# A change to a kernel

A Trainium2 kernel in raw Bass. Each change is traced through the code before it is run; then its result is given, and at the end why.

## The inputs

From the reference program:

~~~python
kernel_name = 'mk_macaron_d1_jaxref_r4_3ccc56'
~~~

The reference program's inputs, by name, type and shape:

~~~text
L0_attn_x: float32 [8, 512, 256]
L0_attn_wq_w: float32 [256, 256]
L0_attn_wk_w: float32 [256, 256]
L0_attn_wv_w: float32 [256, 256]
L0_attn_q_norm_w: float32 [256]
L0_attn_k_norm_w: float32 [256]
L0_attn_alpha_w: float32 [1, 16384]
L0_attn_theta_w: float32 [1, 16384]
L0_attn_eta_w: float32 [1, 16384]
L0_attn_mem_w0: float32 [512, 256]
L0_attn_mem_w1: float32 [256, 512]
L0_attn_mem_ln_w: float32 [256]
L0_ffn_router_w: float32 [256, 8]
L0_ffn_router_b: float32 [8]
L0_ffn_sw1: float32 [256, 512]
L0_ffn_sb1: float32 [512]
L0_ffn_sw2: float32 [512, 256]
L0_ffn_sb2: float32 [256]
L0_ffn_rw1: float32 [8, 256, 512]
L0_ffn_rb1: float32 [8, 512]
L0_ffn_rw2: float32 [8, 512, 256]
L0_ffn_rb2: float32 [8, 256]
~~~

## The kernel

This version passes the check below. Parts that the changes do not touch are left out, as marked.

~~~python
# ... lines 1 to 5 stand in the diff
NM = S // CH
NT = B * CH // 128
TOK = NT * 128
I = 512
E = 8
NU = E + 1
DC, IC = D // 128, I // 128
WE = DC * I + IC * D
MEMW = IC * D + DC * I + D
# ... lines 15 to 31 stand in the diff
        self.sem, self.per = sem, per
    def at(self, occurrence, k=None):
        return occurrence * self.per + (self.per if k is None else k)
def macaron_kernel(nc, x_in, w_experts, w_attn, mem_in, consts_in, out):
    F, H = mybir.dt.float32, mybir.dt.float16
# ... lines 37 to 39 left out
    with ctx:
        def sb(name, shape, dt=F):
            return ctx.enter_context(nc.sbuf_tensor(name, shape, dt))
        def ev(name, per=1):
            return Event(ctx.enter_context(nc.semaphore(name)), per)
# ... lines 45 to 50 left out
        cst = sb("cst", [128, NC_COLS])
# ... lines 52 to 57 left out
        mem = sb("mem", [128, MEMW])
        sur = sb("sur", [128, MEMW])
        w1n = sb("w1n", [128, DC, I])
        reg_a = sb("reg_a", [128, MEMW])
        reg_b = sb("reg_b", [128, WE])
        reg_c = sb("reg_c", [128, NT, D])
        reg_d = sb("reg_d", [128, NT, D])
        reg_e = sb("reg_e", [128, NT * D])
        reg_f = sb("reg_f", [128, DC, TOK])
        kn = sb("kn", [128, NT, D])
        kv = sb("kv", [128, NT, D])
        hp = sb("hp", [128, NT, I])
        d2 = sb("d2", [128, NT, I])
# ... lines 71 to 73 left out
        lg = sb("lg", [128, 10, NT, E])
# ... lines 75 to 79 left out
        ones = cst[:, C_ONE:C_ONE + 128]
        aw = cst[:, C_AW:C_AW + 3 * D].rearrange("p (g d) -> p g d", g=3)
        knb, qnb = cst[:, C_KN:C_KN + D], cst[:, C_QN:C_QN + D]
# ... lines 83 to 101 stand in the diff
        mem_ln = mem[:, IC * D + DC * I:MEMW]
        at_sm = [0]
        def col(n):
# ... lines 105 to 115 stand in the diff
        waited = [col(1) for _ in range(5)]
        def bank(name):
            return ctx.enter_context(nc.psum_tensor(name, [128, 512], F))
# ... lines 119 to 130 stand in the diff
        ones_col = ev("shared_weight_set")
        mm1_ps = ev("hidden_in_psum", IC)
# ... lines 133 to 143 left out
        ln_lo = [ev(f"{n}_lnT_lo", DC) for n in nm]
        lg_ps, lg_v = ev("logits_in_psum"), ev("router_steps", 19)
        ex_ok = ev("router_exp")
        wt_ps, wt_ok = ev("weightsT_in_psum"), ev("weightsT_copied")
        b_ps, b_ok = ev("bias_in_psum", 2), ev("bias_added", 2)
        g_v, g_ps, g_th, g_ok = ev("gate_dots", 3), ev("gates_in_psum"), ev("gate_tanh", 2), ev("gates", 2)
# ... lines 150 to 160 stand in the diff
        bw, dy_ok = ev("backward_steps", 6), ev("dy_done", NT)
        dln_ps, dln_ok = ev("dln_in_psum"), ev("dln_copied")
        dyt_ps, dyt_ok = ev("dyT_in_psum", DC), ev("dyT_copied", DC)
        dh_ps, dz_ok = ev("dh_in_psum", NT), ev("dz_done", NT)
        dw_ps, dw_ok, dw_sq = ev("dW_in_psum", 4), ev("dW_copied", 4), ev("grad_squares", 2)
# ... lines 166 to 171 stand in the diff
        @block.sync
        def _(sp_eng):
            eng = sp_eng
            def load_x(M, src):
                eng.dma_start(xt[:, M % 2, :, :].rearrange("p j d -> p (j d)"), src)\
                   .then_inc(x_ld.sem, 16)
# ... lines 178 to 183 stand in the diff
                eng.wait_ge(w_lo.sem, w_lo.at(k - 2))
                if k < NU:
                    eng.dma_start(stage[k % 2], w_experts[:, k, :]).then_inc(stage_ld[k % 2].sem, 16)
                else:
                    eng.dma_start(stage[k % 2][:, 0:3 * DC * D], w_attn).then_inc(stage_ld[k % 2].sem, 16)
# ... lines 189 to 207 left out
            eng.wait_ge(x_st.sem, x_st.at(2 * NM - 1))
        @block.gpsimd
        def _(pool):
            pool.memset(neg_half, -0.5).then_inc(pool_c.sem, 1)
# ... lines 212 to 217 stand in the diff
                pool.tensor_tensor(var_eps[n], mv[:, n, :, 1], ln_eps, ALU.add)\
                    .then_inc(ln_ve[n].sem, 1)
                pool.wait_ge(ln_ve[n].sem, ln_ve[n].at(occ))
                pool.tensor_tensor(rstd[n], var_eps[n], neg_half, ALU.pow).then_inc(ln_rs[n].sem, 1)
            def rms_inv(ms, ms_eps, r, have, mid, done, occ):
                pool.wait_ge(have.sem, have.at(occ))
                pool.tensor_tensor(ms_eps, ms, rms_eps, ALU.add).then_inc(mid.sem, 1)
                pool.wait_ge(mid.sem, mid.at(occ))
                pool.tensor_tensor(r, ms_eps, neg_half, ALU.pow).then_inc(done.sem, 1)
            def k_rms(a):
# ... lines 228 to 242 stand in the diff
                ln_rstd(1, a)
                k_rms(a)
                y_rms(a)
            ln_rstd(0, 0)
            ln_rstd(0, 1)
# ... lines 248 to 255 stand in the diff
                ln_rstd(0, M + 1)
        @block.tensor
        def _(pe):
            def products(out_ap, pairs):
                for n, (lhs, rhs) in enumerate(pairs):
                    last = pe.matmul(out_ap, lhs, rhs, start=(n == 0), stop=(n == len(pairs) - 1))
                return last
            def guard(*waits):
                for event, value in waits:
                    pe.wait_ge(event.sem, value)
# ... lines 266 to 276 left out
            def mm2(M, e):
                u = NU * M + e
                pe.wait_ge(hid_lo.sem, hid_lo.at(u))
                for b in range(2):
                    if not (isinstance(M, int) and M == 0 and e == 0):
                        pe.wait_ge(acc_ok.sem, acc_ok.at(u - 1, b + 1))
                    for j in (2 * b, 2 * b + 1):
# ... lines 284 to 289 left out
                        last = products(ps_y[b][:, (j % 2) * D:(j % 2 + 1) * D], pairs)
                    last.then_inc(mm2_ps.sem, 1)
            def transposes(src, banks, done, occ_wait, *guards):
                guard(occ_wait, *guards)
                for c, ps in enumerate(banks):
                    for j in range(NT):
# ... lines 296 to 302 stand in the diff
                for j in range(NT):
                    t = slice(j * 128, (j + 1) * 128)
                    pairs = []
# ... lines 306 to 309 left out
                    last = products(ps_s[2][:, j * E:(j + 1) * E], pairs)
                last.then_inc(lg_ps.sem, 1)
            def weights_t(M):
                guard((lg_v, lg_v.at(M)))
                for j in range(NT):
                    last = pe.transpose(ps_s[3][0:NU, j * 128:(j + 1) * 128], wgt[:, j, :], ident)
                last.then_inc(wt_ps.sem, 1)
# ... lines 317 to 323 left out
            def gates(a, *guards):
                guard((g_v, g_v.at(a)), *guards)
                pe.matmul(ps_s[2][:, 0:NT], blk, gate_in[:, 0:NT], start=True, stop=True)
                pe.matmul(ps_s[2][:, NT:NT + 2], ones, gate_in[:, NT:NT + 2], start=True, stop=True)\
                  .then_inc(g_ps.sem, 1)
# ... lines 329 to 338 left out
            def project_kv(a, *guards):
                project(a, 0, 2 * D, lambda j: ps_s[j][:, :], *guards)
            def project_q(a, *guards):
                project(a, 2 * DC * D, D, lambda j: ps_s[j // 2][:, (j % 2) * D:(j % 2 + 1) * D], *guards)
            def k_t(a, *guards):
                transposes(kn, ps_s[2:4], kt_ps, (k_ok, k_ok.at(a)), *guards)
            def z(a, *guards):
# ... lines 346 to 353 stand in the diff
                guard((ht_ok, ht_ok.at(a)))
# ... lines 355 to 367 stand in the diff
                    t = slice(j * 128, (j + 1) * 128)
                    products(ps_s[j][:, :], [(dyt[:, c, t], w1n[:, c, :]) for c in range(DC)])\
                        .then_inc(dh_ps.sem, 1)
            def dw(a):
                guard((dz_ok, dz_ok.at(a)))
                for b in range(2):
                    for c in (2 * b, 2 * b + 1):
                        last = products(ps_s[b][:, (c % 2) * D:(c % 2 + 1) * D],
# ... lines 376 to 380 left out
                        .then_inc(dw_ps.sem, 1)
            def w1_natural(a, *guards):
# ... lines 383 to 389 stand in the diff
                guard((ln_lo[0], ln_lo[0].at(M)))
# ... lines 391 to 393 left out
                for e in range(NU):
# ... lines 395 to 401 left out
                    for step in fill.get(2 * e + 1, ()):
                        step()
# ... lines 404 to 429 stand in the diff
            guard((rw_l, rw_l.at(0)))
            router(0)
# ... lines 432 to 434 left out
            with pe.Fori(1, NM - 1) as M:
                experts(M, scan_fill(M - 1, M))
# ... lines 437 to 464 stand in the diff
                act.wait_ge(stage_ld[k % 2].sem, stage_ld[k % 2].at(k // 2))
                if k < NU:
                    copy(we_hi[:, k, :], stage[k % 2], SW).then_inc(w_hi.sem, 1)
                else:
                    copy(wa_hi[:, :], stage[k % 2][:, 0:3 * DC * D], SW).then_inc(w_hi.sem, 1)
# ... lines 470 to 487 left out
            def ln_high(n, occ):
                dst, banks = (fx_hi[:, occ % 2, :, :], ps_s[2:4]) if n == 0 else (ax_hi, ps_s[0:2])
                for c in range(DC):
                    act.wait_ge(ln_tp[n].sem, ln_tp[n].at(occ, c + 1))
                    copy(dst[:, c, :], banks[c][:, :], SX).then_inc(ln_hi[n].sem, 1)
            def router_exp(M):
                act.wait_ge(lg_v.sem, lg_v.at(M, 3))
                act.activation(lg[:, 2, :, :], lg[:, 1, :, :], ACT.Exp).then_inc(ex_ok.sem, 1)
            def weights_t(M):
                act.wait_ge(wt_ps.sem, wt_ps.at(M))
                copy(d2[0:NU, 0, :], ps_s[3][0:NU, :]).then_inc(wt_ok.sem, 1)
            def gates(a):
                act.wait_ge(g_ps.sem, g_ps.at(a))
# ... lines 501 to 510 stand in the diff
                    act.wait_ge(p_sq.sem, p_sq.at(a, j))
# ... lines 512 to 546 stand in the diff
                for j in range(NT):
                    copy(pr[:, j, :], pr[:, j, :], y_r[:, j:j + 1]).then_inc(dy_ok.sem, 1)
            def dyt_copy(a):
                act.wait_ge(dln_ps.sem, dln_ps.at(a))
                copy(grad[:, IC * D + DC * I:MEMW], ps_s[0][:, 0:D]).then_inc(dln_ok.sem, 1)
                for c in range(DC):
                    act.wait_ge(dyt_ps.sem, dyt_ps.at(a, c + 1))
                    copy(dyt[:, c, :], ps_s[2 + c][:, :]).then_inc(dyt_ok.sem, 1)
# ... lines 555 to 561 stand in the diff
                act.wait_ge(dln_ok.sem, dln_ok.at(a))
                act.activation(junk, grad[:, IC * D + DC * I:MEMW], ACT.Square, accum_out=nrm[:, 1:2])\
                   .then_inc(dw_sq.sem, 1)
# ... lines 565 to 571 stand in the diff
                    if e < NU - 1:
# ... lines 573 to 577 left out
                    for step in fill.get(2 * e + 1, ()):
                        step()
# ... lines 580 to 599 stand in the diff
                        lambda: h_t(a, False), lambda: y(a), lambda: y_norm(a)]
            act.wait_ge(c_in.sem, c_in.at(0))
            copy(rw_hi[:, :], cst[:, C_RW:C_RW + DC * E], SW).then_inc(rw_h.sem, 1)
            ln_high(0, 0)
            split_weights(0)
            router_exp(0)
# ... lines 606 to 628 stand in the diff
        def _(dve):
            def low(dst, src, hi, scale):
                return dve.scalar_tensor_tensor(dst, src, scale, hi, ALU.mult, ALU.subtract)
            def over_d(c):
                return c.unsqueeze(2).to_broadcast([128, NT, D])
            def over_tiles(row, n=D):
                return row.unsqueeze(1).to_broadcast([128, NT, n])
# ... lines 636 to 646 left out
            def accumulate(M, e):
# ... lines 648 to 654 left out
                for b in range(2):
                    dve.wait_ge(mm2_ps.sem, mm2_ps.at(u, b + 1))
                    for j in (2 * b, 2 * b + 1):
                        w = wacc[:, M % 2, j, e:e + 1] if e < E else 0.5 / (SH * SW)
                        x = xt[:, M % 2, j, :]
                        last = dve.scalar_tensor_tensor(x, ps_y[b][:, (j % 2) * D:(j % 2 + 1) * D], w, x,
# ... lines 661 to 667 stand in the diff
                for j in range(NT):
                    dve.bn_stats(stats[:, n, j, :], xt[:, occ % 2, j, :]).then_inc(ln_st[n].sem, 1)
                dve.wait_ge(ln_st[n].sem, ln_st[n].at(occ))
# ... lines 671 to 674 left out
                for j in range(NT):
                    dve.tensor_scalar(dst[:, j, :], xt[:, occ % 2, j, :], mv[:, n, j, 0:1],
                                      rstd[n][:, j:j + 1], ALU.subtract, ALU.mult).then_inc(ln_xn[n].sem, 1)
            def ln_low(n, occ):
                f_lo, f_hi = fx_lo[:, occ % 2, :, :], fx_hi[:, occ % 2, :, :]
                dst, hi, banks = (f_lo, f_hi, ps_s[2:4]) if n == 0 else (ax_lo, ax_hi, ps_s[0:2])
# ... lines 681 to 688 stand in the diff
                    dve.wait_ge(lg_v.sem, lg_v.at(M, k[0]))
                def over_e(c):
# ... lines 691 to 699 stand in the diff
                step(dve.tensor_reduce(tot, lg[:, 2, :, :], AX.X, ALU.add))
# ... lines 701 to 722 left out
            def gate_dots(a):
                k = [0]
                def step(ins):
                    k[0] += 1
                    ins.then_inc(g_v.sem, 1)
                    dve.wait_ge(g_v.sem, g_v.at(a, k[0]))
# ... lines 729 to 731 left out
                for g in range(3):
                    dst = gate_in if g == 0 else gate_dot[:, g * NT:(g + 1) * NT]
                    for j in range(NT):
                        last = dve.tensor_tensor_reduce(out=products[g][:, j, :], in0=xna[:, j, :], in1=aw[:, g, :],
                                                        scale=1.0, scalar=0.0, op0=ALU.mult, op1=ALU.add,
                                                        accum_out=dst[:, j:j + 1])
# ... lines 738 to 740 left out
            def gates(a):
                dve.wait_ge(g_th.sem, g_th.at(a))
                dve.tensor_scalar(gate[:, :], gate_tanh[:, :], 0.5, 0.5, ALU.mult, ALU.add).then_inc(g_ok.sem, 1)
                dve.wait_ge(g_ok.sem, g_ok.at(a, 1))
# ... lines 745 to 753 stand in the diff
                for j in range(NT):
                    dve.scalar_tensor_tensor(kn[:, j, :], sp[:, j, 0:D], k_r[:, j:j + 1], weight,
                                             ALU.mult, ALU.mult).then_inc(k_ok.sem, 1)
            def project_kv(a):
                project(a, 2 * D, lambda j: ps_s[j][:, :], knb, True)
                dve.wait_ge(k_ok.sem, k_ok.at(a))
                dve.scalar_tensor_tensor(kv[:, :, :], sp[:, :, D:2 * D], -0.5 / (SX * SW), kn[:, :, :],
                                         ALU.mult, ALU.add).then_inc(kv_ok.sem, 1)
            def project_q(a):
                project(a, D, lambda j: ps_s[j // 2][:, (j % 2) * D:(j % 2 + 1) * D], qnb, False)
            def z(a):
                for j in range(NT):
# ... lines 766 to 777 stand in the diff
                def step(ins):
                    k[0] += 1
                    ins.then_inc(event.sem, 1)
                    dve.wait_ge(event.sem, event.at(occ, k[0]))
                return step
            def backward_pred(a):
# ... lines 784 to 811 left out
            def dz_step(a):
                for j in range(NT):
                    dve.wait_ge(dh_ps.sem, dh_ps.at(a, j + 1))
                    dve.scalar_tensor_tensor(dz[:, j, :], d2[:, j, :], 1.0, ps_s[j][:, :], ALU.add, ALU.mult)\
                       .then_inc(dz_ok.sem, 1)
            def norm_sum(a):
                dve.wait_ge(dw_sq.sem, dw_sq.at(a))
                dve.scalar_tensor_tensor(nrm_sum, nrm[:, 1:2], 1.0 / 128, nrm[:, 0:1], ALU.mult, ALU.add)\
                   .then_inc(n_v.sem, 1)
# ... lines 821 to 848 left out
            def attn_ln(a):
# ... lines 850 to 909 stand in the diff
    import numpy as np
    import concourse.bacc as bacc
    from concourse import mybir as mb
    from concourse.bass_utils import run_bass_kernel_spmd
    def get(name):
        return np.asarray(inputs["L0_" + name])
    def by_rows(w):
        return w.reshape(-1, 128, w.shape[1]).transpose(1, 0, 2).reshape(128, -1)
    def on_all(row):
        return np.broadcast_to(row.reshape(1, -1), (128, row.size))
# ... lines 920 to 926 left out
    mem = np.concatenate([by_rows(w1.T), by_rows(w0.T), on_all(get("attn_mem_ln_w"))], 1)
    f32 = x.dtype
    p = np.arange(128)
    b1 = np.concatenate([get("ffn_rb1"), get("ffn_sb1")[None]]).reshape(NU * IC, 128).T
    b2 = np.zeros((128, D), f32)
# ... lines 932 to 940 stand in the diff
    nc = bacc.Bacc("TRN2", target_bir_lowering=False, num_devices=1)
    args = {n: nc.dram_tensor(n, a.shape, mb.dt.from_np(a.dtype), kind="ExternalInput").ap()
# ... lines 943 to 947 left out
~~~

## The check

Each version is built for the chip and then run in the instruction-level simulator with its race detector on. The run must end, and the outputs must be finite and agree with the reference within bounds. A version can fail by a data race, a semaphore race, a deadlock, NaN or inf, wrong values, a read of memory that it has not written, or a refusal by the build. The simulator fills memory that was never written with NaN and refuses most reads of bytes that still belong to an earlier tile.

## Change 1, to the kernel above

~~~diff
--- before.py
+++ after.py
@@ -1,5 +1,5 @@
 import concourse.bass as bass
-from concourse import bass_isa, mybir
+from concourse import mybir
 from contextlib import ExitStack
 B, S, D = 8, 512, 256
 CH = 64
@@ -15,17 +15,21 @@
 SX = 64.0
 SW = 64.0
 SH = 16.0
+SK = 16.0
 LN_EPS, RMS_EPS = 1e-5, 1e-6
+H_SCALE = 0.5 * SH / (SK * SW)
 GRAD = 2.0 * 0.01 / (B * CH * D)
-C_ID, C_BLK, C_ONE = 0, 128, 256
-C_AW = 384
-C_KN = C_AW + 3 * D
-C_QN = C_KN + D
-C_B1 = C_QN + D
+C_ID = 0
+C_B1 = C_ID + 128
 C_RB = C_B1 + NU * IC
 C_REV = C_RB + E
 C_RW = C_REV + E
-C_B2 = C_RW + DC * E
+C_BLK = C_RW + DC * E
+C_ONE = C_BLK + 128
+C_AW = C_ONE + 128
+C_KN = C_AW + 3 * D
+C_QN = C_KN + D
+C_B2 = C_QN + D
 NC_COLS = C_B2 + D
 class Event:
     def __init__(self, sem, per):
@@ -83,19 +87,28 @@
         rb = cst[:, C_RB:C_RB + E]
         rev = cst[:, C_REV:C_REV + E]
         b2 = cst[0:NU, C_B2:C_B2 + D]
+        def parts(region, chunks, width):
+            both = region.bitcast(H)
+            n = chunks * width
+            return tuple(both[:, k * n:(k + 1) * n].rearrange("p (c w) -> p c w", c=chunks) for k in range(2))
         stage = [reg_a[:, 0:WE], reg_b[:, :]]
         tnh = reg_a[:, 0:NT * I].rearrange("p (j i) -> p j i", j=NT)
-        ht = reg_a[:, 0:IC * TOK].rearrange("p (c t) -> p c t", c=IC)
+        ht_hi, ht_lo = parts(reg_a[:, 0:IC * TOK], IC, TOK)
         grad = reg_a
         sp = reg_b[:, :].rearrange("p (j i) -> p j i", j=NT)
         dz = sp
         xna, yn = reg_c, reg_c
-        xnf, gy = reg_d, reg_d
-        half = reg_e[:, :].bitcast(H)
-        ax_hi = half[:, 0:DC * TOK].rearrange("p (c t) -> p c t", c=DC)
-        ax_lo = half[:, DC * TOK:2 * DC * TOK].rearrange("p (c t) -> p c t", c=DC)
+        gy = reg_d
+        reg_b4 = reg_b[:, 0:NT * D].rearrange("p (j d) -> p j d", j=NT)
+        def xnf(M):
+            return reg_d if isinstance(M, int) and M < 2 else reg_b4
+        ax_hi, ax_lo = parts(reg_e[:, :], DC, TOK)
         pr = reg_e[:, :].rearrange("p (j d) -> p j d", j=NT)
-        kt, dyt = reg_f, reg_f
+        kt_hi, kt_lo = parts(reg_f[:, :, :].rearrange("p c t -> p (c t)"), DC, TOK)
+        dyt = reg_f
+        w0_hi, w0_lo = parts(d2[:, 2:4, :].rearrange("p a i -> p (a i)"), DC, I)
+        w1_hi, w1_lo = parts(reg_d[:, :, :].rearrange("p j d -> p (j d)"), IC, D)
+        tnh_q = hp
         junk = reg_f[:, 0, 0:D]
         mem_w1t = mem[:, 0:IC * D].rearrange("p (c d) -> p c d", c=IC)
         mem_w0t = mem[:, IC * D:IC * D + DC * I].rearrange("p (c i) -> p c i", c=DC)
@@ -105,11 +118,11 @@
             at_sm[0] += n
             return sm[:, at_sm[0] - n:at_sm[0]]
         var_eps, rstd = [col(NT), col(NT)], [col(NT), col(NT)]
-        neg_half, pos_half, ln_eps, rms_eps = col(NT), col(1), col(NT), col(NT)
+        neg_half, pos_half, ln_eps, rms_eps, unscale = col(NT), col(1), col(NT), col(NT), col(NT)
         gate_dot = col(3 * NT)
         gate_in, gate_tanh, gate = col(NT + 2), col(NT + 2), col(NT + 2)
         k_ms, k_ms_eps, k_r = col(NT), col(NT), col(NT)
-        y_ms, y_ms_eps, y_r = col(NT), col(NT), col(NT)
+        y_ms, y_ms_eps, y_r, y_rs = col(NT), col(NT), col(NT), col(NT)
         dot, dot_neg = col(NT), col(NT)
         nrm, nrm_sum, nrm_all, nrm_root = col(2), col(1), col(1), col(1)
         nrm_c = [col(1) for _ in range(3)]
@@ -119,12 +132,12 @@
         ps_h = [bank(f"ps_h{i}") for i in range(2)]
         ps_y = [bank(f"ps_y{i}") for i in range(2)]
         ps_s = [bank(f"ps_s{i}") for i in range(4)]
-        c_in = ev("constants_loaded", 16)
+        c_in, c_rest = ev("constants_loaded", 16), ev("more_constants_loaded", 16)
         mem_ld = ev("memory_loaded", 16)
         stage_ld = [ev(f"stage{i}_loaded", 16) for i in range(2)]
         x_ld = ev("x_loaded", 16)
         x_st = ev("x_stored", 16)
-        pool_c = ev("pool_constants", 4)
+        pool_c = ev("pool_constants", 5)
         w_hi, w_lo = ev("weights_hi"), ev("weights_lo")
         rw_h, rw_l = ev("router_weights_hi"), ev("router_weights_lo")
         nscale = ev("norm_weights_scaled")
@@ -150,11 +163,11 @@
         p_ps, p_th, p_s = ev("proj_in_psum", NT), ev("proj_tanh", NT), ev("proj_silu", NT)
         p_sq, p_ve, p_r = ev("k_mean_square", NT), ev("k_ms_eps"), ev("k_rms_inv")
         k_ok, kv_ok = ev("k_done", NT), ev("k_minus_v")
-        kt_ps, kt_ok = ev("kT_in_psum", DC), ev("kT_copied", DC)
+        kt_ps, kt_h, kt_ok = ev("kT_in_psum", DC), ev("kT_hi", DC), ev("kT_lo", DC)
         z_ps, z_th, h_ok = ev("z_in_psum", NT), ev("z_tanh", NT), ev("hidden_mem", NT)
         d2_ok = ev("silu_derivative", 2)
-        ht_ps, ht_ok = ev("hT_in_psum", IC), ev("hT_copied", IC)
-        y_ps, y_sq, y_ve, y_ri = ev("y_in_psum", 2), ev("y_mean_square", NT), ev("y_ms_eps"), ev("y_rms_inv")
+        ht_ps, ht_h, ht_ok = ev("hT_in_psum", IC), ev("hT_hi", IC), ev("hT_lo", IC)
+        y_ps, y_sq, y_ve, y_ri = ev("y_in_psum", 2), ev("y_mean_square", NT), ev("y_ms_eps"), ev("y_rms_inv", 2)
         y_n = ev("y_normalised", NT)
         pred_v = ev("memory_out", 2)
         x_att = ev("attention_added")
@@ -166,6 +179,7 @@
         n_v, n_sum, n_rt = ev("norm_partial"), ev("norm_summed"), ev("norm_root")
         clip = ev("clip_steps", 4)
         sur_ok = ev("surprise_updated")
+        mem_hi, mem_lo = ev("memory_hi", 2), ev("memory_lo", 2)
         mem_ok = ev("memory_in_place")
         w1_ps, w1_ok = ev("w1_in_psum", DC), ev("w1_copied", DC)
         block = ctx.enter_context(nc.Block())
@@ -178,6 +192,8 @@
             eng.dma_start(xt[:, 0, :, :].rearrange("p j d -> p (j d)"), x_in[:, 0, :]).then_inc(x_ld.sem, 16)
             for k in range(2):
                 eng.dma_start(stage[k], w_experts[:, k, :]).then_inc(stage_ld[k].sem, 16)
+            eng.dma_start(cst[:, C_BLK:NC_COLS], consts_in[:, C_BLK:NC_COLS]).then_inc(c_rest.sem, 16)
+            eng.dma_start(mem[:, :], mem_in).then_inc(mem_ld.sem, 16)
             eng.wait_ge(x_ld.sem, x_ld.at(0))
             load_x(1, x_in[:, 1, :])
             for k in range(2, NU + 1):
@@ -212,6 +228,7 @@
             pool.memset(pos_half, 0.5).then_inc(pool_c.sem, 1)
             pool.memset(ln_eps, LN_EPS).then_inc(pool_c.sem, 1)
             pool.memset(rms_eps, RMS_EPS).then_inc(pool_c.sem, 1)
+            pool.memset(unscale, 1.0 / (SH * SW)).then_inc(pool_c.sem, 1)
             pool.wait_ge(pool_c.sem, pool_c.at(0))
             def ln_rstd(n, occ):
                 pool.wait_ge(ln_mv[n].sem, ln_mv[n].at(occ))
@@ -228,15 +245,19 @@
                 rms_inv(k_ms, k_ms_eps, k_r, p_sq, p_ve, p_r, a)
             def y_rms(a):
                 rms_inv(y_ms, y_ms_eps, y_r, y_sq, y_ve, y_ri, a)
-            def scan(a, next_tile=None):
+                pool.wait_ge(y_ri.sem, y_ri.at(a, 1))
+                pool.tensor_tensor(y_rs, y_r, unscale, ALU.mult).then_inc(y_ri.sem, 1)
+            def scan(a, next_tile=None, after_y=None):
                 ln_rstd(1, a)
                 k_rms(a)
                 if next_tile is not None:
                     ln_rstd(0, next_tile)
                 y_rms(a)
+                if after_y is not None:
+                    after_y()
                 pool.wait_ge(n_v.sem, n_v.at(a))
                 pool.tensor_tensor(waited[4], rms_eps[:, 0:1], rms_eps[:, 0:1], ALU.add)
-                pool.partition_all_reduce(nrm_all, nrm_sum, 128, bass_isa.ReduceOp.add).then_inc(n_sum.sem, 1)
+                pool.partition_all_reduce(nrm_all, nrm_sum, 128, bass.bass_isa.ReduceOp.add).then_inc(n_sum.sem, 1)
                 pool.wait_ge(n_sum.sem, n_sum.at(a))
                 pool.tensor_tensor(nrm_root, nrm_all, pos_half, ALU.pow).then_inc(n_rt.sem, 1)
             def apply(a):
@@ -248,8 +269,9 @@
             with pool.Fori(1, NM - 1) as M:
                 scan(M - 1, M + 1)
             scan(NM - 2)
-            scan(NM - 1)
-            apply(NM)
+            scan(NM - 1, after_y=lambda: ln_rstd(1, NM))
+            k_rms(NM)
+            y_rms(NM)
             ln_rstd(0, NM)
             with pool.Fori(NM, 2 * NM - 1) as M:
                 apply(M + 1)
@@ -296,7 +318,7 @@
                         last = pe.transpose(ps[:, j * 128:(j + 1) * 128], src[:, j, c * 128:(c + 1) * 128], ident)
                     last.then_inc(done.sem, 1)
             def ln_t(n, occ, *guards):
-                src, banks = (xnf, ps_s[2:4]) if n == 0 else (xna, ps_s[0:2])
+                src, banks = (xnf(occ), ps_s[2:4]) if n == 0 else (xna, ps_s[0:2])
                 transposes(src, banks, ln_tp[n], (ln_xn[n], ln_xn[n].at(occ)), *guards)
             def router(M, *guards):
                 guard((ln_lo[0], ln_lo[0].at(M)), *guards)
@@ -346,8 +368,11 @@
                 guard((kt_ok, kt_ok.at(a)), *guards)
                 for j in range(NT):
                     t = slice(j * 128, (j + 1) * 128)
-                    products(ps_s[j][:, :], [(kt[:, c, t], mem_w0t[:, c, :]) for c in range(DC)])\
-                        .then_inc(z_ps.sem, 1)
+                    pairs = []
+                    for c in range(DC):
+                        pairs += [(kt_hi[:, c, t], w0_hi[:, c, :]), (kt_hi[:, c, t], w0_lo[:, c, :]),
+                                  (kt_lo[:, c, t], w0_hi[:, c, :])]
+                    products(ps_s[j][:, :], pairs).then_inc(z_ps.sem, 1)
             def h_t(a, *guards):
                 transposes(hp, ps_s, ht_ps, (h_ok, h_ok.at(a)), *guards)
             def y(a):
@@ -355,13 +380,16 @@
                 for b in range(2):
                     for j in (2 * b, 2 * b + 1):
                         t = slice(j * 128, (j + 1) * 128)
-                        last = products(ps_s[b][:, (j % 2) * D:(j % 2 + 1) * D],
-                                        [(ht[:, c, t], mem_w1t[:, c, :]) for c in range(IC)])
+                        pairs = []
+                        for c in range(IC):
+                            pairs += [(ht_hi[:, c, t], w1_hi[:, c, :]), (ht_hi[:, c, t], w1_lo[:, c, :]),
+                                      (ht_lo[:, c, t], w1_hi[:, c, :])]
+                        last = products(ps_s[b][:, (j % 2) * D:(j % 2 + 1) * D], pairs)
                     last.then_inc(y_ps.sem, 1)
             def dln_dyt(a):
                 guard((dy_ok, dy_ok.at(a)))
                 products(ps_s[0][:, 0:D], [(ones, gy[:, j, :]) for j in range(NT)]).then_inc(dln_ps.sem, 1)
-                transposes(pr, ps_s[2:4], dyt_ps, (w1_ok, w1_ok.at(a)))
+                transposes(pr, ps_s[2:4], dyt_ps, (dy_ok, dy_ok.at(a)))
             def dh(a):
                 guard((dyt_ok, dyt_ok.at(a)), (dln_ok, dln_ok.at(a)))
                 for j in range(NT):
@@ -383,7 +411,7 @@
                 guard((mem_ok, mem_ok.at(a)), *guards)
                 for dc in range(DC):
                     for c in range(IC):
-                        last = pe.transpose(ps_s[2 + dc][:, c * 128:(c + 1) * 128],
+                        last = pe.transpose(ps_s[dc][:, c * 128:(c + 1) * 128],
                                             mem_w1t[:, c, dc * 128:(dc + 1) * 128], ident)
                     last.then_inc(w1_ps.sem, 1)
             def experts(M, fill, first=False):
@@ -404,26 +432,25 @@
             def scan_fill(a, M, more=True):
                 fill = {
                     2: [lambda: ln_t(1, a), lambda: weights_t(M)],
-                    3: [lambda: gates(a)],
-                    4: [lambda: project_kv(a, (g_th, g_th.at(a)), (wt_ok, wt_ok.at(M)))],
-                    5: [lambda: biases(M, (p_s, p_s.at(a)))],
-                    6: [lambda: k_t(a)],
-                    7: [lambda: z(a, (b_ok, b_ok.at(M)), (mem_ok, mem_ok.at(a)))],
+                    3: [lambda: w1_natural(a, (ln_lo[1], ln_lo[1].at(a)))],
+                    4: [lambda: project_kv(a, (w1_ok, w1_ok.at(a)), (wt_ok, wt_ok.at(M)))],
+                    5: [lambda: biases(M, (p_s, p_s.at(a))), lambda: gates(a)],
+                    6: [lambda: k_t(a, (g_th, g_th.at(a)))],
+                    7: [lambda: z(a, (b_ok, b_ok.at(M)), (mem_lo, mem_lo.at(a)))],
                     9: [lambda: h_t(a)],
-                    11: [lambda: y(a)],
-                    12: [lambda: w1_natural(a)],
-                    15: [lambda: dln_dyt(a)],
-                    16: [lambda: dh(a)],
-                    17: [lambda: dw(a)],
+                    10: [lambda: y(a)],
+                    13: [lambda: dln_dyt(a)],
+                    14: [lambda: dh(a)],
+                    15: [lambda: dw(a)],
                 }
                 if more:
                     fill[8] = [lambda: ln_t(0, M + 1, (h_ok, h_ok.at(a)))]
                     fill[9] = [lambda: h_t(a, (ln_lo[0], ln_lo[0].at(M + 1)))]
-                    fill[10] = [lambda: router(M + 1, (ht_ok, ht_ok.at(a)))]
-                    fill[12] = [lambda: w1_natural(a, (lg_v, lg_v.at(M + 1, 1)))]
+                    fill[11] = [lambda: router(M + 1, (ht_ok, ht_ok.at(a)))]
+                    fill[13] = [lambda: guard((lg_v, lg_v.at(M + 1, 1))), lambda: dln_dyt(a)]
                 return fill
             def apply_steps(a, *guards):
-                return [lambda: ln_t(1, a, *guards), lambda: project_q(a, (b_ok, b_ok.at(a - 1))), lambda: k_t(a),
+                return [lambda: ln_t(1, a, *guards), lambda: project_q(a), lambda: k_t(a),
                         lambda: z(a), lambda: h_t(a), lambda: y(a)]
             guard((c_in, c_in.at(0)))
             ln_t(0, 0)
@@ -437,28 +464,30 @@
             experts(NM - 1, scan_fill(NM - 2, NM - 1, more=False))
             tail = scan_fill(NM - 1, NM - 1, more=False)
             tail[2].pop()
-            del tail[5]
+            tail[5] = [lambda: gates(NM - 1, (p_s, p_s.at(NM - 1)))]
             for place in sorted(tail):
                 for step in tail[place]:
                     step()
-            for step in apply_steps(NM, (dw_ok, dw_ok.at(NM - 1)), (mem_ok, mem_ok.at(NM))):
+            for step in apply_steps(NM, (dw_ok, dw_ok.at(NM - 1)))[0:3]:
+                step()
+            guard((mem_lo, mem_lo.at(NM)))
+            for step in apply_steps(NM)[3:]:
                 step()
             ln_t(0, NM)
             router(NM)
             def apply_fill(M):
                 steps = apply_steps(M + 1)
-                return {2: [lambda: weights_t(M)], 4: steps[0:1],
-                        5: [lambda: biases(M, (ln_lo[1], ln_lo[1].at(M + 1)))], 6: steps[1:2], 8: steps[2:3],
-                        9: steps[3:4], 11: steps[4:5], 13: steps[5:6],
-                        16: [lambda: ln_t(0, M + 1)], 17: [lambda: router(M + 1)]}
+                return {2: [steps[0], lambda: weights_t(M)], 4: steps[1:2],
+                        5: [lambda: biases(M, (p_s, p_s.at(M + 1)))], 6: steps[2:3],
+                        7: [lambda: guard((b_ok, b_ok.at(M))), steps[3]], 9: steps[4:5], 10: steps[5:6],
+                        14: [lambda: ln_t(0, M + 1)], 15: [lambda: router(M + 1)]}
             with pe.Fori(NM, 2 * NM - 1) as M:
                 experts(M, apply_fill(M))
             M = 2 * NM - 1
             experts(M, {2: [lambda: weights_t(M)], 5: [lambda: biases(M)]})
         @block.scalar
         def _(act):
-            act.dma_start(cst[:, :], consts_in).then_inc(c_in.sem, 16)
-            act.dma_start(mem[:, :], mem_in).then_inc(mem_ld.sem, 16)
+            act.dma_start(cst[:, 0:C_BLK], consts_in[:, 0:C_BLK]).then_inc(c_in.sem, 16)
             def copy(dst, src, scale=1.0):
                 return act.activation(dst, src, ACT.Copy, scale=scale)
             def split_weights(k):
@@ -501,10 +530,10 @@
                 act.activation(gate_tanh[:, 0:NT], ps_s[2][:, 0:NT], ACT.Tanh, scale=0.5).then_inc(g_th.sem, 1)
                 act.activation(gate_tanh[:, NT:NT + 2], ps_s[2][:, NT:NT + 2], ACT.Tanh, scale=0.5 / B)\
                    .then_inc(g_th.sem, 1)
-            def project(a, width, where, ready):
+            def project(a, width, where, ready, dst):
                 for j in range(NT):
                     act.wait_ge(p_ps.sem, p_ps.at(a, ready(j)))
-                    act.activation(tnh[:, j, 0:width], where(j), ACT.Tanh, scale=0.5 / (SX * SW))\
+                    act.activation(dst[:, j, 0:width], where(j), ACT.Tanh, scale=0.5 / (SX * SW))\
                        .then_inc(p_th.sem, 1)
                 for j in range(NT):
                     act.wait_ge(p_s.sem, p_s.at(a, j + 1))
@@ -512,35 +541,35 @@
                     act.activation(junk, sp[:, j, 0:D], ACT.Square, scale=1.0 / (2 * SX * SW * D ** 0.5),
                                    accum_out=k_ms[:, j:j + 1]).then_inc(p_sq.sem, 1)
             def project_kv(a):
-                project(a, 2 * D, lambda j: ps_s[j][:, :], lambda j: j + 1)
+                project(a, 2 * D, lambda j: ps_s[j][:, :], lambda j: j + 1, tnh)
             def project_q(a):
                 project(a, D, lambda j: ps_s[j // 2][:, (j % 2) * D:(j % 2 + 1) * D],
-                        lambda j: 2 * (j // 2) + 2)
+                        lambda j: 2 * (j // 2) + 2, tnh_q)
             def k_t(a):
                 act.wait_ge(p_sq.sem, p_sq.at(a))
                 for c in range(DC):
                     act.wait_ge(kt_ps.sem, kt_ps.at(a, c + 1))
-                    copy(kt[:, c, :], ps_s[2 + c][:, :]).then_inc(kt_ok.sem, 1)
+                    copy(kt_hi[:, c, :], ps_s[2 + c][:, :], SK).then_inc(kt_h.sem, 1)
             def z(a):
                 for j in range(NT):
                     act.wait_ge(z_ps.sem, z_ps.at(a, j + 1))
-                    act.activation(tnh[:, j, :], ps_s[j][:, :], ACT.Tanh, scale=0.5).then_inc(z_th.sem, 1)
+                    act.activation(tnh[:, j, :], ps_s[j][:, :], ACT.Tanh, scale=0.5 / (SK * SW)).then_inc(z_th.sem, 1)
             def h_t(a, backward):
                 if backward:
                     act.wait_ge(d2_ok.sem, d2_ok.at(a))
                 for c in range(IC):
                     act.wait_ge(ht_ps.sem, ht_ps.at(a, c + 1))
-                    copy(ht[:, c, :], ps_s[c][:, :], 0.5).then_inc(ht_ok.sem, 1)
+                    copy(ht_hi[:, c, :], ps_s[c][:, :], H_SCALE).then_inc(ht_h.sem, 1)
             def y(a):
                 for j in range(NT):
                     act.wait_ge(y_ps.sem, y_ps.at(a, j // 2 + 1))
                     act.wait_ge(y_sq.sem, y_sq.at(a, j))
                     act.activation(junk, ps_s[j // 2][:, (j % 2) * D:(j % 2 + 1) * D], ACT.Square,
-                                   scale=1.0 / D ** 0.5, accum_out=y_ms[:, j:j + 1]).then_inc(y_sq.sem, 1)
+                                   scale=1.0 / (SH * SW * D ** 0.5), accum_out=y_ms[:, j:j + 1]).then_inc(y_sq.sem, 1)
             def y_norm(a):
                 act.wait_ge(y_ri.sem, y_ri.at(a))
                 for j in range(NT):
-                    copy(yn[:, j, :], ps_s[j // 2][:, (j % 2) * D:(j % 2 + 1) * D], y_r[:, j:j + 1])\
+                    copy(yn[:, j, :], ps_s[j // 2][:, (j % 2) * D:(j % 2 + 1) * D], y_rs[:, j:j + 1])\
                         .then_inc(y_n.sem, 1)
             def dy(a):
                 act.wait_ge(bw.sem, bw.at(a))
@@ -555,7 +584,8 @@
             def dw(a):
                 for b in range(4):
                     act.wait_ge(dw_ps.sem, dw_ps.at(a, b + 1))
-                    copy(grad[:, b * 512:(b + 1) * 512], ps_s[b][:, :], 0.5).then_inc(dw_ok.sem, 1)
+                    copy(grad[:, b * 512:(b + 1) * 512], ps_s[b][:, :], 0.5 / (SK * SW) if b < 2 else 0.5)\
+                        .then_inc(dw_ok.sem, 1)
                 act.wait_ge(dw_ok.sem, dw_ok.at(a))
                 act.activation(d2[:, :, :].rearrange("p j i -> p (j i)"), grad[:, 0:IC * D + DC * I],
                                ACT.Square, accum_out=nrm[:, 0:1]).then_inc(dw_sq.sem, 1)
@@ -565,7 +595,11 @@
             def w1_natural(a):
                 for c in range(DC):
                     act.wait_ge(w1_ps.sem, w1_ps.at(a, c + 1))
-                    copy(w1n[:, c, :], ps_s[2 + c][:, :]).then_inc(w1_ok.sem, 1)
+                    copy(w1n[:, c, :], ps_s[c][:, :]).then_inc(w1_ok.sem, 1)
+            def memory_high(occ):
+                act.wait_ge(mem_ok.sem, mem_ok.at(occ))
+                copy(w0_hi, mem_w0t, SW).then_inc(mem_hi.sem, 1)
+                copy(w1_hi, mem_w1t, SW).then_inc(mem_hi.sem, 1)
             def experts(M, fill, prep=()):
                 hidden(M, 0)
                 for e in range(NU):
@@ -580,20 +614,21 @@
             def scan_fill(a, M, more=True):
                 fill = {
                     2: [lambda: ln_high(1, a), lambda: weights_t(M)],
-                    3: [lambda: gates(a)],
+                    3: [lambda: w1_natural(a)],
                     4: [lambda: project_kv(a)],
+                    5: [lambda: gates(a)],
                     6: [lambda: k_t(a)],
                     7: [lambda: z(a)],
                     9: [lambda: h_t(a, True)],
-                    11: [lambda: y(a)],
-                    12: [lambda: y_norm(a), lambda: w1_natural(a)],
-                    14: [lambda: dy(a)],
-                    15: [lambda: dyt_copy(a)],
-                    17: [lambda: dw(a)],
+                    10: [lambda: y(a), lambda: y_norm(a)],
+                    12: [lambda: dy(a)],
+                    13: [lambda: dyt_copy(a)],
+                    15: [lambda: dw(a)],
+                    17: [lambda: memory_high(a + 1)],
                 }
                 if more:
                     fill[8] = [lambda: ln_high(0, M + 1)]
-                    fill[10] = [lambda: router_exp(M + 1)]
+                    fill[13] = [lambda: router_exp(M + 1), lambda: dyt_copy(a)]
                 return fill
             def apply_steps(a):
                 return [lambda: ln_high(1, a), lambda: project_q(a), lambda: k_t(a), lambda: z(a),
@@ -606,23 +641,28 @@
             split_weights(1)
             experts(0, {2: [lambda: weights_t(0)], 8: [lambda: ln_high(0, 1)],
                         10: [lambda: router_exp(1)]}, prep=range(NU - 1))
+            memory_high(0)
             with act.Fori(1, NM - 1) as M:
                 experts(M, scan_fill(M - 1, M))
             experts(NM - 1, scan_fill(NM - 2, NM - 1, more=False))
             tail = scan_fill(NM - 1, NM - 1, more=False)
             tail[2].pop()
+            del tail[17]
             for place in sorted(tail):
                 for step in tail[place]:
                     step()
-            for step in apply_steps(NM):
+            for step in apply_steps(NM)[0:3]:
+                step()
+            memory_high(NM)
+            for step in apply_steps(NM)[3:]:
                 step()
             ln_high(0, NM)
             router_exp(NM)
             with act.Fori(NM, 2 * NM - 1) as M:
                 steps = apply_steps(M + 1)
-                experts(M, {2: [lambda: weights_t(M)], 4: steps[0:1], 6: steps[1:2], 8: steps[2:3],
-                            9: steps[3:4], 11: steps[4:5], 13: steps[5:6], 14: steps[6:7],
-                            16: [lambda: ln_high(0, M + 1)], 17: [lambda: router_exp(M + 1)]})
+                experts(M, {2: [steps[0], lambda: weights_t(M)], 4: steps[1:2], 6: steps[2:3],
+                            7: steps[3:4], 9: steps[4:5], 10: steps[5:7],
+                            14: [lambda: ln_high(0, M + 1)], 15: [lambda: router_exp(M + 1)]})
             M = 2 * NM - 1
             experts(M, {2: [lambda: weights_t(M)]})
         @block.vector
@@ -661,7 +701,7 @@
                                                         ALU.mult, ALU.add)
                     last.then_inc(acc_ok.sem, 1)
             def layer_norm(n, occ, *waits):
-                dst = xnf if n == 0 else xna
+                dst = xnf(occ) if n == 0 else xna
                 for event, value in waits:
                     dve.wait_ge(event.sem, value)
                 dve.memset(waited[2 * n], 0.0)
@@ -681,8 +721,13 @@
                 for c in range(DC):
                     dve.wait_ge(ln_hi[n].sem, ln_hi[n].at(occ, c + 1))
                     low(dst[:, c, :], banks[c][:, :], hi[:, c, :], SX).then_inc(ln_lo[n].sem, 1)
+            def logits(M):
+                dve.wait_ge(lg_ps.sem, lg_ps.at(M))
+                dve.scalar_tensor_tensor(lg[:, 0, :, :], ps_s[2][:, 0:NT * E].rearrange("p (j e) -> p j e", j=NT),
+                                         1.0 / (SX * SW), over_tiles(rb, E), ALU.mult, ALU.add)\
+                   .then_inc(lg_v.sem, 1)
             def router(M):
-                k = [0]
+                k = [1]
                 def step(ins):
                     k[0] += 1
                     ins.then_inc(lg_v.sem, 1)
@@ -691,9 +736,7 @@
                     return c.unsqueeze(2).to_broadcast([128, NT, E])
                 top, rnk, tot, inv = lg[:, 3, :, 0], lg[:, 3, :, 1], lg[:, 3, :, 2], lg[:, 3, :, 3]
                 prob, rest, eq, order, s1, s2 = (lg[:, n, :, :] for n in range(4, 10))
-                dve.wait_ge(lg_ps.sem, lg_ps.at(M))
-                step(dve.scalar_tensor_tensor(lg[:, 0, :, :], ps_s[2][:, 0:NT * E].rearrange("p (j e) -> p j e", j=NT),
-                                              1.0 / (SX * SW), over_tiles(rb, E), ALU.mult, ALU.add))
+                dve.wait_ge(lg_v.sem, lg_v.at(M, 1))
                 step(dve.tensor_reduce(top, lg[:, 0, :, :], AX.X, ALU.max))
                 step(dve.tensor_tensor(lg[:, 1, :, :], lg[:, 0, :, :], over_e(top), ALU.subtract))
                 dve.wait_ge(ex_ok.sem, ex_ok.at(M))
@@ -745,9 +788,10 @@
                 dve.tensor_scalar(gate[:, NT:NT + 1], gate_tanh[:, NT:NT + 1], -0.5, 0.5, ALU.mult, ALU.add)\
                    .then_inc(g_ok.sem, 1)
             def project(a, width, where, weight, with_v):
+                src = tnh if with_v else tnh_q
                 for j in range(NT):
                     dve.wait_ge(p_th.sem, p_th.at(a, j + 1) if with_v else p_th.at(a, 2 * (j // 2) + 2))
-                    dve.scalar_tensor_tensor(sp[:, j, 0:width], tnh[:, j, 0:width], 1.0, where(j),
+                    dve.scalar_tensor_tensor(sp[:, j, 0:width], src[:, j, 0:width], 1.0, where(j),
                                              ALU.add, ALU.mult).then_inc(p_s.sem, 1)
                 dve.wait_ge(p_r.sem, p_r.at(a))
                 dve.wait_ge(p_s.sem, p_s.at(a))
@@ -766,12 +810,24 @@
                     dve.wait_ge(z_th.sem, z_th.at(a, j + 1))
                     dve.scalar_tensor_tensor(hp[:, j, :], tnh[:, j, :], 1.0, ps_s[j][:, :], ALU.add, ALU.mult)\
                        .then_inc(h_ok.sem, 1)
+            def k_low(a):
+                for c in range(DC):
+                    dve.wait_ge(kt_h.sem, kt_h.at(a, c + 1))
+                    low(kt_lo[:, c, :], ps_s[2 + c][:, :], kt_hi[:, c, :], SK).then_inc(kt_ok.sem, 1)
+            def h_low(a):
+                for c in range(IC):
+                    dve.wait_ge(ht_h.sem, ht_h.at(a, c + 1))
+                    low(ht_lo[:, c, :], ps_s[c][:, :], ht_hi[:, c, :], H_SCALE).then_inc(ht_ok.sem, 1)
+            def memory_low(occ):
+                for n, (dst, src, hi) in enumerate(((w0_lo, mem_w0t, w0_hi), (w1_lo, mem_w1t, w1_hi))):
+                    dve.wait_ge(mem_hi.sem, mem_hi.at(occ, n + 1))
+                    low(dst, src, hi, SW).then_inc(mem_lo.sem, 1)
             def derivative(a):
                 dve.wait_ge(h_ok.sem, h_ok.at(a))
                 dve.scalar_tensor_tensor(d2[:, :, :], tnh[:, :, :], 1.0, hp[:, :, :], ALU.subtract, ALU.mult)\
                    .then_inc(d2_ok.sem, 1)
                 dve.wait_ge(d2_ok.sem, d2_ok.at(a, 1))
-                dve.scalar_tensor_tensor(d2[:, :, :], d2[:, :, :], -0.5, tnh[:, :, :], ALU.mult, ALU.add)\
+                dve.scalar_tensor_tensor(d2[:, :, :], d2[:, :, :], -0.5 / (SK * SW), tnh[:, :, :], ALU.mult, ALU.add)\
                    .then_inc(d2_ok.sem, 1)
             def step_of(event, occ, first=0):
                 k = [first]
@@ -850,60 +906,70 @@
                 return lambda: layer_norm(1, a, (acc_ok, acc_ok.at(NU * a + E)), (b_ok, b_ok.at(a)))
             def scan_fill(a, M, more=True):
                 fill = {
-                    0: [attn_ln(a), lambda: gate_dots(a)],
-                    2: [lambda: ln_low(1, a)],
-                    3: [lambda: gates(a)],
+                    0: [attn_ln(a)],
+                    2: [lambda: ln_low(1, a), lambda: gate_dots(a)],
                     4: [lambda: project_kv(a)],
                     5: [lambda: biases(M)],
+                    6: [lambda: gates(a), lambda: k_low(a)],
                     7: [lambda: z(a)],
                     8: [lambda: derivative(a)],
-                    12: [lambda: backward_pred(a)],
-                    14: [lambda: backward_rms(a)],
-                    16: [lambda: dz_step(a)],
-                    17: [lambda: norm_sum(a), lambda: update(a)],
+                    9: [lambda: h_low(a)],
+                    11: [lambda: backward_pred(a)],
+                    12: [lambda: backward_rms(a)],
+                    14: [lambda: dz_step(a)],
+                    16: [lambda: norm_sum(a)],
+                    17: [lambda: update(a), lambda: memory_low(a + 1)],
                 }
                 if more:
-                    fill[6] = [lambda: layer_norm(0, M + 1, (x_ld, x_ld.at(M + 1)))]
+                    fill[6].append(lambda: layer_norm(0, M + 1, (x_ld, x_ld.at(M + 1))))
                     fill[8] = [lambda: ln_low(0, M + 1), lambda: derivative(a)]
-                    fill[10] = [lambda: router(M + 1)]
+                    fill[11].insert(0, lambda: logits(M + 1))
+                    fill[13] = [lambda: router(M + 1)]
                 return fill
             def apply_steps(a):
-                return [lambda: layer_norm(1, a, (x_ld, x_ld.at(a))), lambda: ln_low(1, a),
-                        lambda: project_q(a), lambda: z(a), lambda: output_y(a)]
+                return [lambda: layer_norm(1, a, (x_ld, x_ld.at(a))), lambda: ln_low(1, a), lambda: project_q(a),
+                        lambda: k_low(a), lambda: z(a), lambda: h_low(a), lambda: output_y(a)]
             dve.wait_ge(c_in.sem, c_in.at(0))
-            dve.tensor_scalar(cst[:, C_KN:C_KN + 2 * D], cst[:, C_KN:C_KN + 2 * D], 0.5 / (SX * SW), None,
-                              ALU.mult).then_inc(nscale.sem, 1)
             dve.memset(wgt[:, :, E:NU], 1.0).then_inc(ones_col.sem, 1)
             dve.wait_ge(rw_h.sem, rw_h.at(0))
             low(rw_lo[:, :], cst[:, C_RW:C_RW + DC * E], rw_hi[:, :], SW).then_inc(rw_l.sem, 1)
             layer_norm(0, 0, (x_ld, x_ld.at(0)))
             ln_low(0, 0)
             split_weights(0)
+            logits(0)
             router(0)
             split_weights(1)
             experts(0, {5: [lambda: biases(0)], 6: [lambda: layer_norm(0, 1, (x_ld, x_ld.at(1)))],
-                        8: [lambda: ln_low(0, 1)], 10: [lambda: router(1)]}, prep=range(NU - 1))
+                        8: [lambda: ln_low(0, 1)], 10: [lambda: logits(1), lambda: router(1)]}, prep=range(NU - 1))
             dve.wait_ge(mem_ld.sem, mem_ld.at(0))
+            dve.memset(sur[:, :], 0.0).then_inc(mem_ok.sem, 1)
+            memory_low(0)
+            dve.wait_ge(c_rest.sem, c_rest.at(0))
+            dve.tensor_scalar(cst[:, C_KN:C_KN + 2 * D], cst[:, C_KN:C_KN + 2 * D], 0.5 / (SX * SW), None,
+                              ALU.mult).then_inc(nscale.sem, 1)
             dve.wait_ge(nscale.sem, nscale.at(0))
-            dve.memset(sur[:, :], 0.0).then_inc(mem_ok.sem, 1)
             with dve.Fori(1, NM - 1) as M:
                 experts(M, scan_fill(M - 1, M))
             experts(NM - 1, scan_fill(NM - 2, NM - 1, more=False))
             tail = scan_fill(NM - 1, NM - 1, more=False)
             del tail[5]
+            steps = apply_steps(NM)
+            tail[14].append(steps[0])
+            tail[16] += [steps[1]]
+            tail[17] = [lambda: update(NM - 1)] + steps[2:4] + [lambda: memory_low(NM)] + steps[4:]
             for place in sorted(tail):
                 for step in tail[place]:
                     step()
-            for step in apply_steps(NM):
-                step()
             layer_norm(0, NM, (x_att, x_att.at(0)))
             ln_low(0, NM)
+            logits(NM)
             router(NM)
             with dve.Fori(NM, 2 * NM - 1) as M:
                 steps = apply_steps(M + 1)
-                experts(M, {2: steps[0:1], 4: steps[1:2], 5: [lambda: biases(M)], 6: steps[2:3], 9: steps[3:4],
-                            14: [steps[4], lambda: layer_norm(0, M + 1, (x_att, x_att.at(M + 1 - NM)))],
-                            16: [lambda: ln_low(0, M + 1)], 17: [lambda: router(M + 1)]})
+                experts(M, {0: steps[0:1], 2: steps[1:2], 4: steps[2:3], 5: [lambda: biases(M)], 6: steps[3:4],
+                            7: steps[4:5], 9: steps[5:6],
+                            11: [steps[6], lambda: layer_norm(0, M + 1, (x_att, x_att.at(M + 1 - NM)))],
+                            14: [lambda: ln_low(0, M + 1)], 15: [lambda: logits(M + 1), lambda: router(M + 1)]})
             M = 2 * NM - 1
             experts(M, {5: [lambda: biases(M)]})
 def kernel(**inputs):
@@ -932,9 +998,9 @@
     b2[0:E], b2[E] = get("ffn_rb2"), get("ffn_sb2")
     gate_w = [np.concatenate([get(f"attn_{n}_w").reshape(CH, D)] * 2) for n in ("theta", "alpha", "eta")]
     consts = np.concatenate([
-        np.eye(128, dtype=f32), (p[:, None] // CH == p[None] // CH).astype(f32), np.ones((128, 128), f32),
-        *gate_w, on_all(get("attn_k_norm_w")), on_all(get("attn_q_norm_w")), b1,
-        on_all(get("ffn_router_b")), on_all(np.arange(E, 0, -1).astype(f32)), by_rows(get("ffn_router_w")), b2], 1)
+        np.eye(128, dtype=f32), b1, on_all(get("ffn_router_b")), on_all(np.arange(E, 0, -1).astype(f32)),
+        by_rows(get("ffn_router_w")), (p[:, None] // CH == p[None] // CH).astype(f32), np.ones((128, 128), f32),
+        *gate_w, on_all(get("attn_k_norm_w")), on_all(get("attn_q_norm_w")), b2], 1)
     arrays = {"x_in": x, "w_experts": w_experts, "w_attn": w_attn, "mem_in": mem,
               "consts_in": consts}
     arrays = {n: np.ascontiguousarray(a) for n, a in arrays.items()}
~~~

### Trace

1. The diff in order:
- The imports drop `bass_isa`. `SK` and `H_SCALE` are added. The columns of `cst` are reordered so that `C_BLK`, `C_ONE`, `C_AW`, `C_KN`, `C_QN` and `C_B2` come last.
- New aliases: fp16 hi/lo halves of `reg_a` (ht), `reg_f` (kt), `d2[:, 2:4]` (w0) and `reg_d` (w1). `xnf` becomes a function, and `tnh_q` is `hp`.
- New columns `unscale` and `y_rs`. New events `c_rest`, `kt_h`, `ht_h`, `mem_hi` and `mem_lo`. `y_ri` becomes 2 per occurrence and `pool_c` 5.
- Sync: two added DMAs, the tail of `cst` and `mem`. Scalar now loads only `cst[:, 0:C_BLK]`.
- Pool: `y_rs`, `after_y`, and a new last scan.
- Tensor: split products for z and y, `w1_natural` in `ps_s[0:2]`, and moved fill places.
- Scalar and vector: high and low copies, `logits` separated from `router`, moved steps, and an overlapped tail.
- Host: `consts` reordered.

2. Column layout. The host order is eye, b1, router_b, rev, router_w, blk, ones, gate_w, k_norm, q_norm, b2. The constants go `C_ID`, `C_B1`, `C_RB`, `C_REV`, `C_RW`, `C_BLK`, `C_ONE`, `C_AW`, `C_KN`, `C_QN`, `C_B2`. They agree item by item, and `C_KN:C_KN + 2 * D` still spans both norms.

3. Alias sizes. Two fp16 parts of `d2[:, 2:4, :]` take 2 * 512 * 4 = 4096 bytes, and w0 needs 2 * (2 * 512) * 2 = 4096. `reg_d` has 4 * 256 * 4 = 4096, and w1 needs 2 * (4 * 256) * 2 = 4096. `reg_a` supplies 8192 bytes for two 4 * 512 fp16 parts. All fit.

4. Does `w0` in `d2` survive? `weights_t` writes only `d2[0:NU, 0, :]`. `derivative` overwrites all of `d2` after `h_ok`. That follows `z_th`, which follows `z_ps`, so the z products are finished. ACT's Square into `d2` in `dw` comes before `memory_high(a + 1)`, which waits `mem_ok`; `update` follows `norm_sum`, which waits `dw_sq`. The rewrite is ordered.

5. Does `w1` in `reg_d` survive? `xnf(0)` and `xnf(1)` use `reg_d`. ACT's `ln_high(0, 1)` waits for both transposes, and `memory_high(0)` follows it. In the loop `xnf(M + 1)` is `reg_b4`, since the loop value is not an int, and `xnf(NM)` has NM = 8, so it is `reg_b4` too. `gy` is produced in the backward phase, after y. The `products` targets in `gate_dots` stand in left-out lines, so nothing is concluded about them.

6. `reg_b4` against `sp`. `project_kv` at place 4 ends its reads of `sp` on DVE before `layer_norm(0, M + 1)` at 6, and ACT's Square reads precede `p_r`, which DVE waited for. `dz` is written at 14, after the transpose was consumed by `ln_low(0, M + 1)` at 8. Closed.

7. Is there a deadlock around `y_ri`? Pool's power makes 2a+1, Pool waits `y_ri.at(a, 1)` = 2a+1, and the multiply makes 2a+2. ACT waits `y_ri.at(a)` = 2a+2. For a=0 these are 1, 1, 2, 2. Closed.

8. Router split. `logits` gives `lg_v` its first step of 19, and `router` starts with `k = [1]` and waits `lg_v.at(M, 1)`. PE's place 13 guards the same value before `dln_dyt` reuses `ps_s[2]`. At 13 ACT's exp waits for step 3, which DVE makes at 13. DVE then waits `ex_ok`. No cycle.

9. PSUM at places 2 to 6. `ln_t(1)` uses banks 0 and 1, and `weights_t` bank 3. `w1_natural` returns to 0 and 1 behind `ln_lo[1]`. `project_kv` waits `w1_ok` and `wt_ok`. `gates` takes bank 2 after the `p_s` guard beside it, and `k_t` waits `g_th`. Closed by those guards.

10. Tail. DVE's `layer_norm(1, NM)` at 14 overwrites `reg_c` after the printed `backward_pred` and `backward_rms` slots. `ln_t(1, NM)` waits `dw_ok.at(NM - 1)`, so `ax_hi`, written only after that transpose, cannot overtake dw's reads of `reg_e`. Pool runs `ln_rstd(1, NM)` after `y_rms(NM - 1)` and before waiting `n_v`, so DVE can reach `norm_sum`. PE holds z until `mem_lo.at(NM)`. Closed.

11. Who covers the tail of `cst`? Its only DMA writer is `eng.dma_start(cst[:, C_BLK:NC_COLS], ...).then_inc(c_rest.sem, 16)`. The only wait is DVE's `dve.wait_ge(c_rest.sem, c_rest.at(0))`, after DVE's `experts(0, ...)`. `c_rest` is a new name, so unchanged left-out lines cannot wait on it. PE's single constants guard is `(c_in, c_in.at(0))`, which now covers only `0:C_BLK`.

12. Readers of that tail on PE. `blk` and `ones` in `gates(a)` wait `g_v`. For a=0 that comes from DVE after its `c_rest` wait, so those close. `b2` is `cst[0:NU, C_B2:C_B2 + D]`, NU rows. The transposed weights are copied to `d2[0:NU, 0, :]`, and `b_ps` is "bias_in_psum", so `b2` is an operand of PE's `biases`, whose body is left out. DVE's `experts(0, ...)` has `5: [lambda: biases(0)]` and consumes PE's bias product. So PE reads `b2` during tile 0, before DVE reaches the `c_rest` wait.

13. Can another chain order this read? `wt_ok`, `lg_v`, `ln_lo[0]` and `rw_l` come from x, expert weights and `c_in`. The expert weights staged at k=2 and k=3 are DMAs issued on SP after the `c_rest` DMA, and PE depends on them through `w_hi` and `w_lo`. That gives issue order at least. The Trainium skill (DMA: Bandwidth & Descriptors) states that completion is not FIFO per issuing engine, and that the ordering an author has is the completion semaphore. A stage load's full count therefore shows that the constants landed only on the SDMA engines that the stage load uses, and these are not counted here. Before the change the `c_in` wait covered these columns. In time the DMA probably lands well before, so a NaN is less likely than a reported unordered pair.

14. The remaining places. `C_KN` scaling follows `c_rest`, and `nscale` is waited on. `mem` is read by ACT only after `mem_ok`, which DVE raises after `mem_ld`. `unscale` is covered by `pool_c.at(0)` = 5.

15. Weighing. The alias and bank changes close on printed waits. The open access is PE's read of `b2` in `biases(0)` against the SP write signalled only by `c_rest`. The forecast is a data race on `cst`. The doubt is whether the race detector takes later DMAs on the same SP queue as ordering it.

Verdict before the run: it fails with a data race (chance of passing: 36 in 100).

### Result

The version passed the check.

## Why change 1 passed

A near version failed with a data race:

~~~text
PsumBankConflict: PSUM bank conflict (core 0): Activation READ(ps_s2) and the earlier PE WRITE(ps_s2) both use PSUM bank 6, partitions 0-31, and nothing orders them: the earlier instruction is PE instruction #6820 and engine Activation is only synchronized with PE instructions through #6812.
Prior Instruction I-3398 :  PE Matmult out=[dt.float32@ps_s2_set+4:[[512, 128], [1, 2]]] in=[dt.float32@sm_set+49:[[128, 128], [1, 2]], dt.float32@cst_set+324:[[1988, 128], [1, 128]]] start_tensor_calc=True stop_tensor_calc=True tile_size=(128, 128) tile_position=(0, 0)  update:S[gates_in_psum]++1
[cut]
~~~

From that version to this one:

~~~diff
--- before.py
+++ after.py
@@ -465,5 +465,5 @@
             tail = scan_fill(NM - 1, NM - 1, more=False)
             tail[2].pop()
-            tail[5].pop(0)
+            tail[5] = [lambda: gates(NM - 1, (p_s, p_s.at(NM - 1)))]
             for place in sorted(tail):
                 for step in tail[place]:
~~~

The easiest break is PSUM bank `ps_s[2]` in the tail. `project_kv` fills `ps_s[j][:, :]` for each tile, ACT reads the banks for Tanh, and DVE reads them for `p_s`. The `gates` matmuls then write `ps_s[2]`.

In the loop, place 5 runs `biases(M, (p_s, p_s.at(a)))` first, so its guard also shields `gates(a)`. The tail drops `biases`. The passing line `tail[5] = [lambda: gates(NM - 1, (p_s, p_s.at(NM - 1)))]` restores that guard. `p_s.at(NM - 1)` needs all NT DVE steps, and each DVE step waits on `p_th`, so the ACT and DVE reads of the bank are done.

The near version's `tail[5].pop(0)` removed `biases` together with its wait and left a bare `gates(a)`. The message names PE Matmult I-3398, writing columns 4 and 5 of `ps_s2` and updating `gates_in_psum`. That is the `ones` matmul on `gate_in[:, NT:NT + 2]`. The conflicting ACT READ is likely the `project_kv` Tanh, since ACT was synchronized with PE only through #6812 and the write is #6820.

The deciding rule, that two engines must not touch one bank and quadrant unordered, is in the message and on the Trainium skill's PSUM page.

The trace in hindsight. Steps 13 and 15 turned an open question, built on steps 11 and 12, into the forecast of a data race. They assumed that the race detector would report PE's likely read of `b2` against the DMA with `then_inc(c_rest.sem, 16)`. Step 13 itself found later stage loads on the same SP queue that PE depends on; the simulator likely accepts that order. No message says so. The skill's DMA page does not accept issue order as completion, but it says that each engine's semaphore increment lands only after every earlier write from that SDMA engine; the chip was not run.

Step 12's "So PE reads `b2`" inferred an unprinted body and should have stayed marked as likely.

Step 9 wrote "`gates` takes bank 2 after the `p_s` guard beside it". In the loop that guard belongs to `biases`; in the tail it holds only because `gates` is given the same guard. Step 10, on the tail, never visited `tail[5]`, the real risk. The old `del tail[5]`, beside the new place 5 holding both `biases` and `gates`, would have shown it. The order on `cst` stands unchanged in the passing version, and the run reported nothing there.

To carry over. When a step relies on a wait carried by its neighbour in the same fill slot, check every derived schedule (`pop`, `del`, tail) that removes the neighbour, and confirm that the wait for the PSUM bank's readers survives.
